# A change to a kernel

A Trainium2 kernel in raw Bass. Each change is traced through the code before it is run; then its result is given, and at the end why.

## The inputs

The reference program's inputs, by name, type and shape:

~~~text
x: float32 [8, 256, 512]
ctx_2048: float32 [8, 256, 512]
mask_BxS2_bk0: bool [8, 256]
g_xattn: float32 [2]
g_ffn: float32 [2]
L0_xattn_QW: float32 [256, 256]
L0_xattn_Qb: float32 [256]
L0_xattn_KW: float32 [256, 256]
L0_xattn_Kb: float32 [256]
L0_xattn_VW: float32 [256, 256]
L0_xattn_Vb: float32 [256]
L0_ffn_gate_weight: float32 [32, 512]
L0_ffn_gate_up_proj: float32 [32, 384, 512]
L0_ffn_down_proj: float32 [32, 512, 192]
L0_ffn_similarity: float32 [32, 32]
L1_ffn_gate_w: float32 [512, 8]
L1_ffn_w1: float32 [8, 512, 256]
L1_ffn_b1: float32 [8, 256]
L1_ffn_w2: float32 [8, 256, 512]
L1_ffn_b2: float32 [8, 512]
L1_ffn_shared_w1: float32 [512, 512]
L1_ffn_shared_b1: float32 [512]
L1_ffn_shared_w2: float32 [512, 512]
L1_ffn_shared_b2: float32 [512]
~~~

## The kernel

This version passes the check below. Parts that the changes do not touch are left out, as marked.

~~~python
import concourse.bass as bass
from concourse import mybir
from concourse.alu_op_type import AluOpType as ALU
from contextlib import ExitStack
F32 = mybir.dt.float32
F16 = mybir.dt.float16
BF16 = mybir.dt.bfloat16
I32 = mybir.dt.int32
U32 = mybir.dt.uint32
U8 = mybir.dt.uint8
ACT = mybir.ActivationFunctionType
AX = mybir.AxisListType
P = 128
NB, S, L = 8, 256, 512
T = NB * S // P
TB = S // P
KC = L // P
EPS = 1e-5
QT = L // P
E0, TOPK, PRIM, F0 = 32, 8, 4, 192
FH = F0 // 2
THRESHOLD = 0.5
ROW = L + E0
# ... lines 24 to 27 left out
NONE = 4096
def at(i, per, k):
    return i * per + k
def flamingo_kernel(nc, x, ctx, ctx_t, mask, gains, w_qkv, b_qkv, gate0, sim, w_up, w_down,
                    gate1, w1, b1, w2, b2, sw1, sb1, sw2, sb2, out):
    es = ExitStack()
    with es:
        def sb(name, shape, dt=F32):
            return es.enter_context(nc.sbuf_tensor(name, shape, dt))
        def sem(name):
            return es.enter_context(nc.semaphore(name))
        x_v = x.rearrange("n (j p) l -> p (n j) l", p=P)
        out_v = out.rearrange("n (j p) l -> p (n j) l", p=P)
        def dram(name, shape):
            return nc.dram_tensor(name, shape, F32, kind="Internal").ap()
# ... lines 43 to 49 left out
        bank = [es.enter_context(nc.psum_tensor(f"bank{i}", [P, 512], F32)) for i in range(8)]
        X = sb("X", [P, T, L])
        XL = sb("XL", [P, T, L])
        xl_flat = XL[:].rearrange("p t l -> p (t l)")
        big = sb("big", [P, 2 * QT * L])
        ident = sb("ident", [P, P])
        eps_t = sb("eps_t", [P, 1])
        gain_in = sb("gain_in", [P, 4])
# ... lines 58 to 61 left out
        W = sb("W", [P, 3, TB, S])
        WB = sb("WB", [P, 3, TB])
        vbg = sb("vbg", [P, TB])
        qkv = sb("qkv", [P, 4 * TB * L])
        qT, kT, C = (qkv[:, k * TB * L:(k + 1) * TB * L].rearrange("p (j l) -> p j l", j=TB) for k in (0, 1, 3))
        v = qkv[:, 2 * TB * L:3 * TB * L].rearrange("p (j e) -> p j e", j=QT)
        attn = big[:, 0:QT * L].rearrange("p (j l) -> p j l", j=QT)
        attnT = big[:, QT * L:].rearrange("p (j l) -> p j l", j=QT)
        negmax = sb("negmax", [P, QT])
        sumexp = sb("sumexp", [P, QT])
        rsum = sb("rsum", [P, QT])
        XN = [sb(f"XN{b}", [P, L]) for b in range(2)]
        XT = [sb(f"XT{b}", [P, KC, P]) for b in range(2)]
        gate0_sb = sb("gate0_sb", [P, KC, E0])
        gate1_sb = sb("gate1_sb", [P, KC, E1])
        simd = sb("simd", [P, P])
        below = sb("below", [P, P], BF16)
        ones_b = sb("ones_b", [P, P], BF16)
        iota_e = sb("iota_e", [P, E0])
        iota_p = sb("iota_p", [P, P, TOPK], F16)
        iota_g = sb("iota_g", [P, G0 + 2, TOPK], F16)
        ones_e = sb("ones_e", [P, E0])
        token1 = sb("token1", [P, T])
        lg = sb("lg", [P, T, E0])
        e32 = sb("e32", [P, T, E0])
        v8 = sb("v8", [P, T, TOPK])
# ... lines 88 to 116 left out
        ended = sb("ended", [E0, G0 + 2], BF16)
# ... lines 118 to 121 left out
        tab = [sb(f"tab{k}", [1, G0 + 2], I32) for k in range(2)]
# ... lines 123 to 125 left out
        XG = [sb(f"XG{b}", [P, ROW]) for b in range(2)]
        gi = [sb(f"gi{b}", [P, 1], I32) for b in range(2)]
        si = [sb(f"si{b}", [P, 1], I32) for b in range(2)]
        XE = sb("XE", [P, KC, P])
# ... lines 130 to 139 left out
        hm = sb("hm", [P, 512])
        hT = sb("hT", [P, KC, P])
        Y = [sb(f"Y{b}", [P, L]) for b in range(2)]
        cw = [sb(f"cw{b}", [P, 1]) for b in range(2)]
        cbuf = sb("cbuf", [P, 2 * TB * L + 2 * KC * S])
        C4 = cbuf[:, 0:2 * TB * L].rearrange("p (b j l) -> p b j l", b=2, j=TB)
        CT = cbuf[:, 2 * TB * L:].rearrange("p (b c m) -> p b c m", b=2, c=KC)
        w1_sb = cbuf[:, 0:2 * KC * F1].rearrange("p (b c f) -> p b c f", b=2, c=KC)
        w2_sb = cbuf[:, 2 * KC * F1:].rearrange("p (b k l) -> p b k l", b=2, k=2)
        mask_u = sb("mask_u", [P, NB, S], U8)
        mmul = qkv[:, 0:NB * S].rearrange("p (n m) -> p n m", n=NB)
        madd = qkv[:, NB * S:].rearrange("p (n m) -> p n m", n=NB)
        vgain = sb("vgain", [P, NB])
        XT4 = big[:, 0:KC * S].rearrange("p (c s) -> p c s", c=KC)
        sc4, attn4, attnT4 = (big[:, KC * S + k * TB * S:KC * S + (k + 1) * TB * S].rearrange("p (j m) -> p j m", j=TB)
                              for k in range(3))
        negmax4 = sb("negmax4", [P, TB])
        sumexp4 = sb("sumexp4", [P, TB])
        rsum4 = sb("rsum4", [P, TB])
        class Log:
            def __init__(self, eng, name):
                self.eng, self.sem, self.n = eng, sem(name), 0
            def __call__(self, ins):
                ins.then_inc(self.sem, 1)
                self.n += 1
            def wait(self):
                self.eng.wait_ge(self.sem, self.n)
# ... lines 167 to 176 left out
        vb_added = sem("vb_added")
        qk_mm, v_mm, s_mm, t_mm, a_mm = (sem(f"{k}_mm") for k in "qk v s t a".split())
        act1 = sem("act1")
        max_ready = sem("max_ready")
        rsum_ok = sem("rsum_ok")
        attn_ready = sem("attn_ready")
        dve1 = sem("dve1")
        st_ok = [sem(f"st_ok{k}") for k in range(4)]
        mv_ok = [sem(f"mv_ok{k}") for k in range(4)]
        x_st = sem("x_st")
        xn2, tr2, xt2, lg2 = sem("xn2"), sem("tr2"), sem("xt2"), sem("lg2")
        row0_st = sem("row0_st")
        exp_in, exp_ok = sem("exp_in"), sem("exp_ok")
        hot_ok, hotT, hotT_ok, simr = sem("hot_ok"), sem("hotT"), sem("hotT_ok"), sem("simr")
        comb_ok = sem("comb_ok")
        comb_st = sem("comb_st")
        chosen_ok, pos_mm = sem("chosen_ok"), sem("pos_mm")
        simr_ok = sem("simr_ok")
        hots_ok = [sem(f"hots_ok{m}") for m in range(2)]
        hots_scaled = [sem(f"hots_scaled{m}") for m in range(2)]
        hots_mm = [sem(f"hots_mm{m}") for m in range(2)]
        ended_ok, tab_mm = sem("ended_ok"), sem("tab_mm")
        lg_ok = sem("lg_ok")
        tab_ok = [sem(f"tab_ok{m}") for m in range(2)]
        lst_ok = sem("lst_ok")
        gathers_begun, adds_begun, pool_done, all_stored = (
            sem(k) for k in "gathers_begun adds_begun pool_done all_stored".split())
        mask_ok, vgain_ok = sem("mask_ok"), sem("vgain_ok")
        c4_in = [sem(f"c4_in{b}") for b in range(2)]
        x3_in = [sem(f"x3_in{q}") for q in range(4)]
        (xn4, x4_mm, xt4, s4_mm, sc_ok, max4, exp4, t4_mm, at4, rs4_ok, r4_mm, dve4) = (
            sem(k) for k in "xn4 x4_mm xt4 s4_mm sc_ok max4 exp4 t4_mm at4 rs4_ok r4_mm dve4".split())
        s_in, b_in, xn5, sb2_ok, sb2_added, yb_ok = (sem(k) for k in "s_in b_in xn5 sb2_ok sb2_added yb_ok".split())
        row1_st = [sem(f"row1_st{b}") for b in range(2)]
        out_st = [sem(f"out_st{b}") for b in range(2)]
        def expert_sems(m, names):
            return {n: sem(f"{n}{m}") for n in names.split()}
        per_tile = "tr_mm xe_ready up_mm hm_ready ht_mm ht_ready down_mm y_ready "
        sparse = per_tile + "wload_a wload_b weights_ready gath_a gath_b gi_ok si_ok cw_ok scattered "
        M0 = expert_sems("0", sparse + "act_ready")
        M1 = expert_sems("1", sparse + "pre_ok")
        MS = expert_sems("_shared", per_tile + "pre_ok")
# ... lines 219 to 224 left out
        def pairs_of(eng, m, gmax):
            return eng.value_load(pairs_i[m][0:1, 0:1], min_val=0, max_val=gmax // 2 - 3) + 3
        @block.sync
        def _(sp):
            def context(n):
                return ctx[bass.ds(n, 1), :, :].rearrange("a (j p) l -> p (a j) l", p=P)
            for q in range(4):
                sp.dma_start(X[:, 4 * q:4 * q + 4, :], x_v[:, 4 * q:4 * q + 4, :]).then_inc(x_in[q], 16)
                if q == 0:
# ... lines 234 to 236 left out
                    sp.dma_start(C, context(0)).then_inc(ctx_in, 16)
            sp.dma_start(gate0_sb[:], gate0).then_inc(r_in, 16)
            sp.dma_start(gate1_sb[:], gate1).then_inc(r_in, 16)
            sp.wait_ge(const_ok, 4)
# ... lines 241 to 250 left out
            for q in range(4):
                sp.wait_ge(xn2, 4 * q + 4)
                sp.dma_start(rows0_v[:, 4 * q:4 * q + 4, 0:L], XL[:, 4 * q:4 * q + 4, :]).then_inc(row0_st, 16)
            sp.wait_ge(comb_ok, 1)
            sp.dma_start(rows0_v[:, :, L:ROW], comb[:]).then_inc(comb_st, 16)
            def load_weights(M, m, n_experts, load):
                def one(e, b, wait):
                    if wait is not None:
                        sp.wait_ge(M["down_mm"], wait)
                    load(e, b, (M["wload_a"], M["wload_b"])[b])
# ... lines 261 to 272 left out
            def load0(e, b, s):
                sp.dma_start(wup[:, b:b + 1, :, :], w_up[bass.ds(e, 1), :, :, :].rearrange("e p c f -> p e c f")).then_inc(s, 16)
                sp.dma_start(wdn[0:FH, b:b + 1, :, :], w_down[bass.ds(e, 1), :, :, :].rearrange("e p k l -> p e k l")).then_inc(s, 16)
            sp.wait_ge(tab_ok[0], 1)
            load_weights(M0, 0, E0, load0)
            def load_ctx4(n, b):
                sp.dma_start(C4[:, b, :, :], context(n)).then_inc(c4_in[b], 16)
                sp.dma_start(CT[:, b:b + 1, :, :], ctx_t[bass.ds(n, 1), :, :, :].rearrange("a p c m -> p a c m")).then_inc(c4_in[b], 16)
# ... lines 281 to 296 left out
            def store_row1(t, b, n):
                sp.wait_ge(xn5, n)
                sp.dma_start(rows1_v[:, bass.ds(t, 1), 0:L],
                             XN[b][:].rearrange("p (a l) -> p a l", a=1)).then_inc(row1_st[b], 16)
            def store_out(t, b, n):
                sp.wait_ge(MS["y_ready"], n)
                sp.dma_start(out_v[:, bass.ds(t, 1), :],
                             Y[b][:].rearrange("p (a l) -> p a l", a=1)).then_inc(out_st[b], 16)
# ... lines 305 to 314 left out
            def load1(e, b, s):
                sp.dma_start(w1_sb[:, b:b + 1, :, :], w1[bass.ds(e, 1), :, :, :].rearrange("e p c f -> p e c f")).then_inc(s, 16)
                sp.dma_start(w2_sb[:, b:b + 1, :, :], w2[bass.ds(e, 1), :, :, :].rearrange("e p k l -> p e k l")).then_inc(s, 16)
# ... lines 318 to 328 left out
        def _(pool):
            pool.memset(ident[:], 0.0).then_inc(const_ok, 1)
            pool.memset(eps_t[:], EPS).then_inc(const_ok, 1)
            pool.memset(ones_b[:], 1.0).then_inc(const_ok, 1)
            pool.memset(simd[:], 0.0).then_inc(const_ok, 1)
            pool.memset(below[:], 1.0).then_inc(const_ok, 1)
# ... lines 335 to 362 left out
            pool.wait_ge(vgain_ok, 1)
            pool.tensor_scalar(mmul, mmul, float(L) ** -0.5, None, ALU.mult).then_inc(mask_ok, 1)
            def experts(M, m, width, rows, dest, gmax):
                pool.wait_ge(lst_ok, m + 1)
                gath = (M["gath_a"], M["gath_b"])
                def gather(g, b, count):
                    pool.tensor_copy(gi[b][:], lst_i[m][:, bass.ds(g, 1)]).then_inc(M["gi_ok"], 1)
                    pool.wait_ge(M["gi_ok"], count)
                    pool.sem_inc(gathers_begun, 1)
                    pool.indirect_dma_start(out=XG[b][:, 0:width], out_offset=None, in_=rows,
                                            in_offset=bass.IndirectOffsetOnAxis(ap=gi[b][:, 0:1], axis=0),
                                            bounds_check=NB * S - 1, oob_is_err=False).then_inc(gath[b], 16)
# ... lines 375 to 377 left out
                def take(g, b, n):
                    pool.wait_ge(M["tr_mm"], n)
                    pool.wait_ge(M["cw_ok"], n)
                    gather(g + 2, b, n + 2)
                def add(g, b, n, added):
                    if added is not None:
                        pool.wait_ge(M["scattered"], added)
                    pool.tensor_copy(si[b][:], lst_i[m][:, bass.ds(g, 1)]).then_inc(M["si_ok"], 1)
                    pool.wait_ge(M["si_ok"], n)
                    pool.wait_ge(M["y_ready"], n + 2)
                    pool.sem_inc(adds_begun, 1)
                    pool.indirect_dma_start(out=dest, out_offset=bass.IndirectOffsetOnAxis(ap=si[b][:, 0:1], axis=0),
                                            in_=Y[b][:], in_offset=None, bounds_check=NB * S - 1,
                                            oob_is_err=False, compute_op=ALU.add).then_inc(M["scattered"], 16)
# ... lines 392 to 403 left out
                for b in range(2):
                    pool.wait_ge(gath[b], at(pairs, 16, 16))
                pool.sem_inc(pool_done, 1)
            pool.wait_ge(row0_st, 16 * 4)
            pool.wait_ge(comb_st, 16)
            pool.wait_ge(x_st, 16 * NB)
            experts(M0, 0, ROW, rows0_d, x2_d, G0)
            pool.wait_ge(sb2_ok, 1)
            with pool.Fori(0, T) as t:
                pool.wait_ge(xn5, at(t, 1, 1))
                pool.tensor_tensor(X[:, bass.ds(t, 1), :], X[:, bass.ds(t, 1), :],
# ... lines 415 to 421 left out
        def _(act):
            act.wait_ge(w_in, 48)
            act.activation(gain[:], gain_in[:], ACT.Tanh).then_inc(gain_ok, 1)
            act.wait_ge(gain_ok, 1)
            act.activation(vbg[:], WB[:, 2, :], ACT.Copy, scale=gain[:, 0:1]).then_inc(vbg_ok, 1)
            act.wait_ge(const_ok, 2)
            def roots(k, lo, hi, count):
                act.wait_ge(mv_ok[k], count)
                act.activation(rstd[k][:, lo:hi, :], mv[k][:, lo:hi, 1:2], ACT.Sqrt,
                               bias=eps_t[:, 0:1]).then_inc(std_ok[k], 1)
            for q in range(4):
                roots(0, 4 * q, 4 * q + 4, 4 * q + 4)
            def project(n):
                for j in range(4):
                    act.wait_ge(qk_mm, at(n, 4, j + 1))
                    dst, b = (qT, 0) if j < 2 else (kT, 1)
                    act.activation(dst[:, j % 2, :], bank[j][:], ACT.Identity,
                                   bias=WB[:, b, j % 2:j % 2 + 1]).then_inc(act1, 1)
            def values(n):
                for j in range(2):
                    act.wait_ge(v_mm, at(n, 2, j + 1))
                    act.activation(v[:, 2 * j:2 * j + 2, :], bank[2 + j][:].rearrange("p (a e) -> p a e", a=2),
                                   ACT.Copy).then_inc(act1, 1)
            def exps(n):
                for j in range(QT):
                    act.wait_ge(max_ready, at(n, QT, j + 1))
                    act.activation(attn[:, j, :], bank[4 + j][:], ACT.Exp, bias=negmax[:, j:j + 1],
                                   accum_out=sumexp[:, j:j + 1]).then_inc(act1, 1)
            project(0)
            values(0)
            exps(0)
            with act.Fori(0, NB - 1) as i:
                project(i + 1)
                values(i + 1)
                exps(i + 1)
            roots(1, 0, T, T)
            def evac2(b, n):
                act.wait_ge(tr2, n)
                act.activation(XT[b][:], bank[b][:].rearrange("p (c q) -> p c q", c=KC), ACT.Copy).then_inc(xt2, 1)
            def evac_logits2(t, b, n):
                act.wait_ge(lg2, n)
                act.activation(lg[:, bass.ds(t, 1), :], bank[4 + b][:, 0:E0].rearrange("p (a e) -> p a e", a=1),
                               ACT.Copy).then_inc(lg_ok, 1)
            act.sem_inc(lg_ok, 2)
            evac2(0, 1)
            with act.Fori(0, T // 2 - 1) as i:
                evac2(1, at(i, 2, 2))
                evac_logits2(i * 2, 0, at(i, 2, 1))
                evac2(0, at(i, 2, 3))
                evac_logits2(i * 2 + 1, 1, at(i, 2, 2))
            evac2(1, T)
            evac_logits2(T - 2, 0, T - 1)
            evac_logits2(T - 1, 1, T)
            act.wait_ge(row0_st, 16 * 4)
            act.wait_ge(exp_in, 2)
            act.activation(e32[:], e32[:], ACT.Exp).then_inc(exp_ok, 1)
            act.activation(e8[:], e8[:], ACT.Exp).then_inc(exp_ok, 1)
            for q in range(4):
                act.wait_ge(hotT, q + 1)
                act.activation(hotT_sb[:, 4 * q:4 * q + 4, :], bank[q][:].rearrange("p (t q) -> p t q", t=4),
                               ACT.Copy).then_inc(hotT_ok, 1)
            for q in range(4):
                act.wait_ge(simr, q + 1)
                act.activation(simr_sb[:, 4 * q:4 * q + 4, :, :],
                               bank[4 + q][:].rearrange("p (t j e) -> p t j e", t=4, j=4),
                               ACT.Copy).then_inc(simr_ok, 1)
            def scale_places(m, K):
                with act.Fori(0, T // 2) as i:
                    for b in range(2):
                        act.wait_ge(hots_ok[m], at(i, 4, 2 * b + 1))
                        act.activation(hot_p[b][:, :, 0:K], hot_p[b][:, :, 0:K], ACT.Copy,
                                       scale=token1[:, bass.ds(i * 2 + b, 1)]).then_inc(hots_scaled[m], 1)
            scale_places(0, TOPK)
            def take_rows(M, n):
                act.wait_ge(M["tr_mm"], n)
                act.activation(XE[:], bank[0][:].rearrange("p (c q) -> p c q", c=KC), ACT.Copy).then_inc(M["xe_ready"], 1)
            def silu(g1):
                act.wait_ge(M0["up_mm"], g1)
                act.activation(sg[:, 0:F0], bank[1][:, 0:F0], ACT.Silu).then_inc(M0["act_ready"], 1)
# ... lines 501 to 511 left out
            def evac4(n):
                for j in range(TB):
                    act.wait_ge(x4_mm, at(n, 2, j + 1))
                    act.activation(XT4[:, :, j * P:(j + 1) * P], bank[j][:].rearrange("p (c q) -> p c q", c=KC),
                                   ACT.Copy).then_inc(xt4, 1)
            def evac_attn4(n):
                act.wait_ge(t4_mm, at(n, 1, 1))
                act.activation(attnT4, bank[2][:].rearrange("p (m s) -> p m s", m=2), ACT.Copy).then_inc(at4, 1)
            def exps4(n):
                for j in range(TB):
                    act.wait_ge(max4, at(n, 2, j + 1))
                    act.activation(attn4[:, j, :], sc4[:, j, :], ACT.Exp, bias=negmax4[:, j:j + 1],
                                   accum_out=sumexp4[:, j:j + 1]).then_inc(exp4, 1)
# ... lines 525 to 533 left out
            def gelu(M, g1, width):
                act.wait_ge(M["pre_ok"], g1)
                act.activation(hm[:, 0:width], sg[:, 0:width], ACT.Gelu).then_inc(M["hm_ready"], 1)
# ... lines 537 to 558 left out
        def _(pe):
            def project(n):
                pe.wait_ge(ctx_in, at(n, 16, 16))
                pe.wait_ge(xl_ready, at(n, 2, 2))
                for j in range(4):
                    w, e = j // 2, j % 2
                    for d in range(TB):
                        rhs = XL[:, bass.ds(n * TB + d, 1), :] if w == 0 else C[:, d, :]
                        mm = pe.matmul(bank[j][:], W[:, w, d, e * P:(e + 1) * P], rhs,
                                       start=(d == 0), stop=(d == TB - 1))
                    mm.then_inc(qk_mm, 1)
            def values(n):
                pe.wait_ge(act1, at(n, 10, 4))
                for lt in range(QT):
                    for d in range(TB):
                        mm = pe.matmul(bank[2 + lt // 2][:, (lt % 2) * S:(lt % 2 + 1) * S],
                                       C[:, d, lt * P:(lt + 1) * P], W[:, 2, d, :],
                                       start=(d == 0), stop=(d == TB - 1))
                    if lt % 2:
                        mm.then_inc(v_mm, 1)
            def scores(n, first):
                for j in range(QT):
                    if not first:
                        pe.wait_ge(dve1, at(n - 1, 6, 6 + j + 1))
                    for e in range(TB):
                        mm = pe.matmul(bank[4 + j][:], qT[:, e, j * P:(j + 1) * P], kT[:, e, :],
                                       start=(e == 0), stop=(e == TB - 1))
                    mm.then_inc(s_mm, 1)
            def transposes(n):
                for j in range(QT):
                    pe.wait_ge(attn_ready, at(n, QT, j + 1))
                    for k in range(QT):
                        mm = pe.transpose(bank[4 + j][:, k * P:(k + 1) * P], attn[:, j, k * P:(k + 1) * P],
                                          ident[:])
                    mm.then_inc(t_mm, 1)
            def apply(n):
                pe.wait_ge(dve1, at(n, 6, 6 + 4))
                for d in range(TB):
                    for k in range(QT):
                        mm = pe.matmul(bank[d][:], v[:, k, d * P:(d + 1) * P], attnT[:, k, :],
                                       start=(k == 0), stop=(k == QT - 1))
                    mm.then_inc(a_mm, 1)
# ... lines 601 to 603 left out
            values(0)
            scores(0, True)
            with pe.Fori(0, NB - 1) as i:
                pe.wait_ge(dve1, at(i, 6, 6))
                pe.wait_ge(act1, at(i, 10, 6))
# ... lines 609 to 613 left out
                scores(i + 1, False)
            transposes(NB - 1)
            pe.wait_ge(dve1, 6 * NB)
            pe.wait_ge(act1, 10 * NB)
            apply(NB - 1)
            def transpose_tile(dst, src, done):
                for c in range(KC):
                    mm = pe.transpose(dst[:, c * P:(c + 1) * P], src[:, c * P:(c + 1) * P], ident[:])
                mm.then_inc(done, 1)
            def tr(t, b, n):
                pe.wait_ge(xn2, n)
                for c in range(KC):
                    mm = pe.transpose(bank[b][:, c * P:(c + 1) * P], XL[:, t, c * P:(c + 1) * P], ident[:])
                mm.then_inc(tr2, 1)
            def logits(b, n):
                pe.wait_ge(xt2, n)
                pe.wait_ge(lg_ok, n)
                for c in range(KC):
                    mm = pe.matmul(bank[4 + b][:, 0:E0], XT[b][:, c, :], gate0_sb[:, c, :],
                                   start=(c == 0), stop=(c == KC - 1))
                mm.then_inc(lg2, 1)
            pe.wait_ge(r_in, 32)
            pe.wait_ge(dve1, 6 * NB + 6)
            tr(0, 0, 1)
            for t in range(T):
                if t + 1 < T:
                    tr(t + 1, (t + 1) % 2, t + 2)
                logits(t % 2, t + 1)
            for t in range(T):
                if t % 4 == 0:
                    pe.wait_ge(hot_ok, t // 4 + 1)
                mm = pe.transpose(bank[t // 4][:, (t % 4) * P:(t % 4 + 1) * P],
                                  hot[:, t, PRIM:TOPK, :].rearrange("p k e -> p (k e)"), ident[:])
                if t % 4 == 3:
                    mm.then_inc(hotT, 1)
            pe.wait_ge(const_ok, 16)
            for t in range(T):
                if t % 4 == 0:
                    pe.wait_ge(hotT_ok, t // 4 + 1)
                mm = pe.matmul(bank[4 + t // 4][:, (t % 4) * P:(t % 4 + 1) * P], hotT_sb[:, t, :], simd[:],
                               start=True, stop=True)
                if t % 4 == 3:
                    mm.then_inc(simr, 1)
            def positions(m, E):
                pe.wait_ge(chosen_ok, m + 1)
                ch = chosen[:, :, 0:E]
                out_pos = bank[0][:, 0:T * E].rearrange("p (t e) -> p t e", t=T)
                pe.matmul(out_pos, below[:], ch, start=True, stop=False)
                for t in range(T - 1):
                    later = T - 1 - t
                    pe.matmul(out_pos[:, t + 1:T, :], ones_b[:],
                              ch[:, t:t + 1, :].to_broadcast([P, later, E]), start=False, stop=False)
                pe.matmul(out_pos, zero_g[:, 0:P], ch, start=False, stop=True)
                for t in range(T):
                    mm = pe.matmul(bank[1][:, 0:E], ones_b[:], ch[:, t, :], start=(t == 0), stop=(t == T - 1))
                mm.then_inc(pos_mm, 1)
            def lists(m, E, K, G):
                pe.wait_ge(ended_ok, m + 1)
                pe.matmul(bank[3][0:1, 0:G + 2], ones_b[0:E, 0:1], ended[0:E, 0:G + 2], start=True,
                          stop=True).then_inc(tab_mm, 1)
                dst = bank[2][:, 0:G + 2]
                pe.sem_inc(hots_mm[m], 2)
                pe.matmul(dst, iota_p[:, :, 0], zero_g[:, 0:G + 2], start=True, stop=False)
                with pe.Fori(0, T // 2) as i:
                    for b in range(2):
                        pe.wait_ge(hots_ok[m], at(i, 4, 2 * b + 2))
                        pe.wait_ge(hots_scaled[m], at(i, 2, b + 1))
                        for k in range(K):
                            mm = pe.matmul(dst, hot_p[b][:, :, k], hot_g[b][:, 0:G + 2, k], start=False, stop=False)
                        mm.then_inc(hots_mm[m], 1)
                pe.matmul(dst, iota_p[:, :, 0], zero_g[:, 0:G + 2], start=False, stop=True).then_inc(hots_mm[m], 1)
            positions(0, E0)
            lists(0, E0, TOPK, G0)
            def down(M, b, ready, free, chunks, size, wd, last_wait):
                pe.wait_ge(M["ht_ready"], ready)
                pe.wait_ge(M["y_ready"], free)
                for k in range(chunks):
                    mm = pe.matmul(bank[3 + b][:], hT[0:size, k, :], wd(k), start=(k == 0), stop=(k == chunks - 1))
                mm.then_inc(M["down_mm"], 1)
            def hidden_transposes(M, n, chunks, size):
                pe.wait_ge(M["hm_ready"], n)
                for k in range(chunks):
                    mm = pe.transpose(bank[2][0:size, k * P:(k + 1) * P], hm[:, k * size:(k + 1) * size], ident[:])
                mm.then_inc(M["ht_mm"], 1)
            def experts(M, m, wu, wd, width, size, gmax):
# ... lines 699 to 702 left out
                def expert_of(g):
                    return pe.value_load(tab[m][0:1, bass.ds(g, 1)], min_val=0, max_val=31)
                def tr(b, n):
                    pe.wait_ge(gath[b], n)
                    transpose_tile(bank[0], XG[b], M["tr_mm"])
                def place(w, e, k):
                    p = bass.ds((e % 2), 1)
                    return w[0:size if w is wd else P, p, k, :]
                def tile(g, b, gcount, i, first, last):
                    e = expert_of(g)
                    pe.wait_ge(M["weights_ready"], e + 1)
                    pe.wait_ge(M["xe_ready"], g + 1)
                    for c in range(KC):
                        mm = pe.matmul(bank[1][:, 0:width], XE[:, c, :], place(wu, e, c), start=(c == 0), stop=(c == KC - 1))
                    mm.then_inc(M["up_mm"], 1)
                    if not last:
                        tr(1 - b, gcount)
                    if not first:
                        ed = expert_of(g - 1)
                        down(M, 1 - b, g, g, 2, size, lambda k: place(wd, ed, k), None)
                    hidden_transposes(M, g + 1, 2, size)
# ... lines 724 to 735 left out
            def tr4(n):
                pe.wait_ge(xn4, at(n, 2, 2))
                for j in range(TB):
                    transpose_tile(bank[j], XN[j], x4_mm)
            def scores4(n, b, cin):
                pe.wait_ge(c4_in[b], cin) if b is not None else None
                pe.wait_ge(xt4, at(n, 2, 2))
                for j in range(TB):
                    for c in range(KC):
                        mm = pe.matmul(bank[5 + j][:, 0:S], XT4[:, c, j * P:(j + 1) * P], CT[:, b, c, :],
                                       start=(c == 0), stop=(c == KC - 1))
                    mm.then_inc(s4_mm, 1)
            def attn_transposes4(n):
                pe.wait_ge(exp4, at(n, 2, 2))
                for j in range(TB):
                    for k in range(2):
                        mm = pe.transpose(bank[2][:, k * S + j * P:k * S + (j + 1) * P],
                                          attn4[:, j, k * P:(k + 1) * P], ident[:])
                mm.then_inc(t4_mm, 1)
            def read4(n, b):
                pe.wait_ge(at4, at(n, 1, 1))
                for j in range(TB):
                    for k in range(2):
                        mm = pe.matmul(bank[3 + j][:], attnT4[:, k, j * P:(j + 1) * P], C4[:, b, k, :],
                                       start=(k == 0), stop=(k == 1))
                    mm.then_inc(r4_mm, 1)
# ... lines 762 to 764 left out
            def step4(n, b, cin):
                tr4(n + 1)
                attn_transposes4(n)
                pe.wait_ge(dve4, at(n, 2, 2))
                read4(n, b)
                scores4(n + 1, 1 - b, cin)
# ... lines 771 to 779 left out
            def tr5(b, n):
                pe.wait_ge(xn5, n)
                transpose_tile(bank[0], XN[b], MS["tr_mm"])
# ... lines 783 to 808 left out
        def _(dve):
# ... lines 810 to 813 left out
            def tile_stats(k, t):
                dve.bn_stats(stats[:, bass.ds(t, 1), :], X[:, bass.ds(t, 1), :]).then_inc(st_ok[k], 1)
            def moments(k, lo, hi):
                dve.wait_ge(st_ok[k], hi)
                for t in range(lo, hi):
                    dve.bn_aggr(mv[k][:, t, :], stats[:, t, :]).then_inc(mv_ok[k], 1)
            def inverse(k, lo, hi, n):
                dve.wait_ge(std_ok[k], n)
                dve.reciprocal(rstd[k][:, lo:hi, :], rstd[k][:, lo:hi, :]).then_inc(rstd_ok[k], 1)
                dve.wait_ge(rstd_ok[k], n)
            def norm(k, dst, t, done):
                dve.tensor_scalar(dst, X[:, bass.ds(t, 1), :], mv[k][:, bass.ds(t, 1), 0:1], rstd[k][:, bass.ds(t, 1), 0:1],
                                  ALU.subtract, ALU.mult).then_inc(done, 1)
# ... lines 827 to 835 left out
            def softmax(n):
                def scale(j):
                    dve.wait_ge(act1, at(n, 10, 7 + j))
                    dve.reciprocal(rsum[:, j:j + 1], sumexp[:, j:j + 1]).then_inc(rsum_ok, 1)
                    dve.wait_ge(rsum_ok, at(n, QT, j + 1))
                    dve.tensor_scalar(attn[:, j, :], attn[:, j, :], rsum[:, j:j + 1], None,
                                      ALU.mult).then_inc(attn_ready, 1)
                for j in range(QT):
                    dve.wait_ge(s_mm, at(n, QT, j + 1))
                    dve.tensor_reduce(negmax[:, j:j + 1], bank[4 + j][:], AX.X, ALU.max,
                                      negate=True).then_inc(max_ready, 1)
                    if j:
                        scale(j - 1)
                scale(QT - 1)
            def outputs(n):
                for j in range(QT):
                    dve.wait_ge(t_mm, at(n, QT, j + 1))
                    dve.tensor_copy(attnT[:, :, j * P:(j + 1) * P],
                                    bank[4 + j][:].rearrange("p (k q) -> p k q", k=QT)).then_inc(dve1, 1)
                for d in range(TB):
                    dve.wait_ge(a_mm, at(n, 2, d + 1))
                    dve.wait_ge(vb_added, at(n, 2, d + 1))
                    xt = X[:, bass.ds(n * TB + d, 1), :]
                    dve.scalar_tensor_tensor(out=xt, in0=bank[d][:].rearrange("p (a l) -> p a l", a=1),
                                             scalar=gain[:, 0:1], in1=xt, op0=ALU.mult, op1=ALU.add).then_inc(dve1, 1)
            def row_stats(k, n, d, own, count):
                dve.wait_ge(own, count)
                tile_stats(k, n * TB + d)
# ... lines 864 to 874 left out
            def xn_tile(k, t, b, done, free_mm, count, stored, scount):
                if free_mm is not None:
                    dve.wait_ge(free_mm, count)
                if stored is not None:
                    dve.wait_ge(stored, scount)
                norm(k, XN[b][:].rearrange("p (a l) -> p a l", a=1), t, done)
            dve.wait_ge(mv_ok[1], T)
            for t in range(T):
                norm(1, XL[:, t:t + 1, :], t, xn2)
            R = Log(dve, "routing_steps")
            def run(ins):
                R(ins)
                R.wait()
# ... lines 888 to 891 left out
            def last(ap, n):
                return ap.unsqueeze(len(ap.shape)).to_broadcast(list(ap.shape) + [n])
            def third(ap, n):
                s = list(ap.shape)
                return ap.unsqueeze(2).to_broadcast([s[0], s[1], n, s[2]])
            dve.wait_ge(const_ok, 15)
            top = v8[:, :, 0:1]
            for q in range(4):
                ts = range(4 * q, 4 * q + 4)
                dve.wait_ge(lg_ok, 2 + 4 * q + 4)
                for t in ts:
                    R(dve.max(v8[:, t, :], lg[:, t, :]))
                R.wait()
                for t in ts:
                    R(dve.max_index(i8[:, t, :], v8[:, t, :], lg[:, t, :]))
                if q == 3:
                    dve.tensor_tensor(e32[:], lg[:], top.to_broadcast([P, T, E0]), ALU.subtract).then_inc(exp_in, 1)
                    dve.tensor_tensor(e8[:], v8[:], top.to_broadcast([P, T, TOPK]), ALU.subtract).then_inc(exp_in, 1)
                R.wait()
# ... lines 911 to 943 left out
            def dispatch(m, E, K, G, hots, room):
# ... lines 945 to 952 left out
                ci, tl, cum, bs = cnt_i[:, 0:E], tiles[:, 0:E], tiles_cum[:, 0:E], base[:, 0:E]
                run(dve.tensor_scalar(ci, bank[1][:, 0:E], float(P - 1), None, ALU.add))
                run(dve.tensor_scalar(ci, ci, 7, None, ALU.arith_shift_right))
                run(dve.tensor_copy(tl, ci))
                run(dve.tensor_tensor_scan(cum, ones_e[:, 0:E], tl, 0.0, ALU.mult, ALU.add))
                run(dve.tensor_tensor(cum_diag[0:E, 0:E], cum[0:E, :], ident[0:E, 0:E], ALU.mult))
                run(dve.tensor_reduce(cum_col[0:E, :], cum_diag[0:E, 0:E], AX.X, ALU.add))
                dve.tensor_scalar(ended[0:E, 0:G + 2], iota_g[0:E, 0:G + 2, 0], cum_col[0:E, 0:1], None,
                                  ALU.is_ge).then_inc(ended_ok, 1)
                run(dve.tensor_scalar(done_i[m][:, 0:E], cum[0:1, :], 1.0, None, ALU.add))
                run(dve.tensor_scalar(pairs_i[m][:], cum[0:1, E - 1:E], 1.0, None, ALU.add))
                run(dve.tensor_scalar(pairs_i[m][:], pairs_i[m][:], 1, None, ALU.arith_shift_right))
                run(dve.tensor_copy(pairs_f[:], pairs_i[m][:]))
                run(dve.tensor_scalar(pairs_i[m][:], pairs_f[:], -3.0, 0.0, ALU.add, ALU.max))
                run(dve.tensor_tensor(bs, cum, tl, ALU.subtract))
                run(dve.tensor_scalar(bs, bs, float(P), None, ALU.mult))
                g = gp[:, :, 0:E]
                run(dve.tensor_tensor(g, bank[0][:, 0:T * E].rearrange("p (t e) -> p t e", t=T),
                                      bs.unsqueeze(1).to_broadcast([P, T, E]), ALU.add))
                run(dve.tensor_tensor(room, hots, third(g, K), ALU.mult))
                dve.wait_ge(tab_mm, m + 1)
                dve.tensor_scalar(tab[m][:, 0:G + 2], bank[3][0:1, 0:G + 2], float(E - 1), None,
                                  ALU.min).then_inc(tab_ok[m], 1)
                s, a = slot[:, :, 0:K], act8[:, :, 0:K]
                run(dve.tensor_reduce(s, room, AX.X, ALU.add))
                run(dve.tensor_scalar(s, s, 1.0, None, ALU.add))
                run(dve.tensor_tensor(s, s, a, ALU.mult))
                run(dve.tensor_scalar(slot_i[:, :, 0:K], s, -1.0, None, ALU.add))
                run(dve.tensor_scalar(part_i[:, :, 0:K], slot_i[:, :, 0:K], P - 1, None, ALU.bitwise_and))
                run(dve.tensor_scalar(slot_i[:, :, 0:K], slot_i[:, :, 0:K], 7, None, ALU.arith_shift_right))
                run(dve.tensor_copy(slot_p[:, :, 0:K], part_i[:, :, 0:K]))
                run(dve.tensor_copy(slot_g[:, :, 0:K], slot_i[:, :, 0:K]))
                with dve.Fori(0, T // 2) as i:
                    for b in range(2):
                        dve.wait_ge(hots_mm[m], at(i, 2, b + 1))
                        for dst, numbers, slots, n in ((hot_p[b], iota_p, slot_p, P), (hot_g[b], iota_g, slot_g, G + 2)):
                            dve.tensor_tensor(dst[:, 0:n, 0:K], numbers[:, 0:n, 0:K],
                                              slots[:, bass.ds(i * 2 + b, 1), 0:K].to_broadcast([P, n, K]),
                                              ALU.is_equal).then_inc(hots_ok[m], 1)
                dve.wait_ge(hots_mm[m], T + 3)
                run(dve.tensor_copy(lst[:, 0:G + 2], bank[2][:, 0:G + 2]))
                run(dve.tensor_scalar(lst2[:, 0:G + 2], lst[:, 0:G + 2], 0.0, float(NONE), ALU.is_equal, ALU.mult))
                dve.scalar_tensor_tensor(out=lst_i[m][:, 0:G + 2], in0=lst[:, 0:G + 2], scalar=-1.0, in1=lst2[:, 0:G + 2],
                                         op0=ALU.add, op1=ALU.add).then_inc(lst_ok, 1)
            dispatch(0, E0, TOPK, G0, hot, wide)
            def hidden_out(M, n, chunks, size):
                dve.wait_ge(M["ht_mm"], n)
                dve.tensor_copy(hT[0:size, 0:chunks, :],
                                bank[2][0:size, 0:chunks * P].rearrange("p (k q) -> p k q", k=chunks)).then_inc(M["ht_ready"], 1)
            def experts(M, m, gmax, size, middle, weighted, n_e, needs_expert):
                pairs = pairs_of(dve, m, gmax)
                gath = (M["gath_a"], M["gath_b"])
                def expert_of(g):
                    return dve.value_load(tab[m][0:1, bass.ds(g, 1)], min_val=0, max_val=n_e - 1)
                def y(g, b, early):
                    ed = expert_of(g) if needs_expert else None
                    dve.wait_ge(M["down_mm"], g + 2)
                    dve.wait_ge(M["cw_ok"], g + 1)
                    if not early:
                        dve.wait_ge(M["scattered"], g * 16 - 16)
                    weighted(g, b, ed)
                def weights(g, b, gcount):
                    e = expert_of(g)
                    dve.wait_ge(gath[b], gcount)
                    dve.wait_ge(M["y_ready"], g + 1)
                    dve.tensor_copy(cw[b][:], XG[b][:, bass.ds(e + L, 1)]).then_inc(M["cw_ok"], 1)
                def tile(g, b, ahead, early=False, first=False):
                    middle(g, expert_of(g) if needs_expert else None)
                    if not first:
                        y(g - 1, 1 - b, early)
                    if ahead is not None:
                        weights(g + 1, 1 - b, ahead)
                    hidden_out(M, g + 1, 2, size)
# ... lines 1026 to 1035 left out
            def middle0(g, e):
                dve.wait_ge(M0["act_ready"], g + 1)
                dve.tensor_tensor(hm[:, 0:F0], bank[1][:, F0:2 * F0], sg[:, 0:F0], ALU.mult).then_inc(M0["hm_ready"], 1)
            def weighted0(g, b, ed):
                dve.tensor_scalar(Y[b][:], bank[3 + b][:], cw[b][:, 0:1], None, ALU.mult).then_inc(M0["y_ready"], 1)
            dve.wait_ge(lst_ok, 1)
            experts(M0, 0, G0, FH, middle0, weighted0, E0, False)
            def stats3(quarters):
                for q in quarters:
                    dve.wait_ge(x3_in[q], 16)
                    for t in range(4 * q, 4 * q + 4):
                        tile_stats(2, t)
                moments(2, 4 * quarters[0], 4 * q + 4)
# ... lines 1049 to 1053 left out
            def norm4(n):
                for j in range(TB):
                    norm(2, XN[j][:].rearrange("p (a l) -> p a l", a=1), n * TB + j, xn4)
            def softmax4(n):
                for j in range(TB):
                    dve.wait_ge(s4_mm, at(n, 2, j + 1))
                    dve.tensor_tensor(sc4[:, j:j + 1, :], bank[5 + j][:, 0:S].rearrange("p (a m) -> p a m", a=1),
                                      mmul[:, bass.ds(n, 1), :], ALU.mult).then_inc(sc_ok, 1)
                    dve.wait_ge(sc_ok, at(n, 4, 2 * j + 1))
                    dve.tensor_tensor(sc4[:, j:j + 1, :], sc4[:, j:j + 1, :], madd[:, bass.ds(n, 1), :],
                                      ALU.add).then_inc(sc_ok, 1)
                    dve.wait_ge(sc_ok, at(n, 4, 2 * j + 2))
                    dve.tensor_reduce(negmax4[:, j:j + 1], sc4[:, j, :], AX.X, ALU.max, negate=True).then_inc(max4, 1)
            def read_out4(n):
                dve.wait_ge(exp4, at(n, 2, 2))
                dve.reciprocal(rsum4[:], sumexp4[:]).then_inc(rs4_ok, 1)
                dve.wait_ge(rs4_ok, at(n, 2, 1))
                dve.tensor_scalar(rsum4[:], rsum4[:], vgain[:, bass.ds(n, 1)], None, ALU.mult).then_inc(rs4_ok, 1)
                dve.wait_ge(rs4_ok, at(n, 2, 2))
                for j in range(TB):
                    dve.wait_ge(r4_mm, at(n, 2, j + 1))
                    xt = X[:, bass.ds(n * TB + j, 1), :]
                    dve.scalar_tensor_tensor(out=xt, in0=bank[3 + j][:].rearrange("p (a l) -> p a l", a=1),
                                             scalar=rsum4[:, j:j + 1], in1=xt, op0=ALU.mult, op1=ALU.add).then_inc(dve4, 1)
            def stats4(n):
                for j in range(TB):
                    row_stats(3, n, j, dve4, at(n, 2, 2 + j + 1))
# ... lines 1081 to 1104 left out
            def y5_tile(g, b, free):
                dve.wait_ge(MS["down_mm"], g + 1)
                dve.wait_ge(sb2_added, g + 1)
                if free is not None:
                    dve.wait_ge(out_st[b], free)
                a1 = "p (a l) -> p a l"
                dve.scalar_tensor_tensor(out=Y[b][:].rearrange(a1, a=1), in0=bank[3 + b][:].rearrange(a1, a=1),
                                         scalar=gain[:, 3:4], in1=X[:, bass.ds(g, 1), :], op0=ALU.mult,
                                         op1=ALU.add).then_inc(MS["y_ready"], 1)
            def tile5(g, b, ahead, first, free):
                dve.wait_ge(MS["up_mm"], g + 1)
                dve.tensor_tensor(sg[:], bank[1][:], sb1_bc, ALU.add).then_inc(MS["pre_ok"], 1)
                if ahead is not None:
                    xn_tile(3, g + 2, b, xn5, MS["tr_mm"], g + 1, row1_st[b], ahead)
                if not first:
                    y5_tile(g - 1, 1 - b, free)
                hidden_out(MS, g + 1, KC, P)
# ... lines 1122 to 1154 left out
            def middle1(g, e):
                dve.wait_ge(M1["up_mm"], g + 1)
                dve.tensor_tensor(sg[:, 0:F1].rearrange("p (a f) -> p a f", a=1),
                                  bank[1][:, 0:F1].rearrange("p (a f) -> p a f", a=1),
                                  b1_bc[:, bass.ds(e, 1), :], ALU.add).then_inc(M1["pre_ok"], 1)
            def weighted1(g, b, ed):
                a1 = "p (a l) -> p a l"
                dve.tensor_tensor(Y[b][:].rearrange(a1, a=1), bank[3 + b][:].rearrange(a1, a=1),
                                  b2_bc[:, bass.ds(ed, 1), :], ALU.add).then_inc(yb_ok, 1)
                dve.wait_ge(yb_ok, g + 1)
                dve.tensor_scalar(Y[b][:], Y[b][:], cw[b][:, 0:1], None, ALU.mult).then_inc(M1["y_ready"], 1)
# ... lines 1166 to 1168 left out
def kernel(**inputs):
# ... lines 1170 to 1173 left out
    def chunks(a, n):
        return a.reshape(n, a.shape[0] // n, a.shape[1]).transpose(1, 0, 2)
# ... lines 1176 to 1194 left out
    aps = {k: nc.dram_tensor(k, v.shape, _mybir.dt.from_np(v.dtype), kind="ExternalInput").ap() for k, v in arrays.items()}
    aps["out"] = nc.dram_tensor("out", (NB, S, L), F32, kind="ExternalOutput").ap()
# ... lines 1197 to 1200 left out
~~~

## The check

Each version is built for the chip and then run in the instruction-level simulator with its race detector on. The run must end, and the outputs must be finite and agree with the reference within bounds. A version can fail by a data race, a semaphore race, a deadlock, NaN or inf, wrong values, a read of memory that it has not written, or a refusal by the build. The simulator fills memory that was never written with NaN and refuses most reads of bytes that still belong to an earlier tile.

## Change 1, to the kernel above

~~~diff
--- before.py
+++ after.py
@@ -71,7 +71,6 @@
         sumexp = sb("sumexp", [P, QT])
         rsum = sb("rsum", [P, QT])
         XN = [sb(f"XN{b}", [P, L]) for b in range(2)]
-        XT = [sb(f"XT{b}", [P, KC, P]) for b in range(2)]
         gate0_sb = sb("gate0_sb", [P, KC, E0])
         gate1_sb = sb("gate1_sb", [P, KC, E1])
         simd = sb("simd", [P, P])
@@ -146,6 +145,8 @@
         CT = cbuf[:, 2 * TB * L:].rearrange("p (b c m) -> p b c m", b=2, c=KC)
         w1_sb = cbuf[:, 0:2 * KC * F1].rearrange("p (b c f) -> p b c f", b=2, c=KC)
         w2_sb = cbuf[:, 2 * KC * F1:].rearrange("p (b k l) -> p b k l", b=2, k=2)
+        XT2 = cbuf[:].rearrange("p (b c q) -> p b c q", b=2, c=KC)
+        lgT = [t[0:E0].rearrange("p c q -> p (c q)") for t in (XE, hT)]
         mask_u = sb("mask_u", [P, NB, S], U8)
         mmul = qkv[:, 0:NB * S].rearrange("p (n m) -> p n m", n=NB)
         madd = qkv[:, NB * S:].rearrange("p (n m) -> p n m", n=NB)
@@ -184,7 +185,7 @@
         st_ok = [sem(f"st_ok{k}") for k in range(4)]
         mv_ok = [sem(f"mv_ok{k}") for k in range(4)]
         x_st = sem("x_st")
-        xn2, tr2, xt2, lg2 = sem("xn2"), sem("tr2"), sem("xt2"), sem("lg2")
+        xn2, tr2, xt2, lgT_mm, lgT_ok, lg_mm, lg_ok = (sem(k) for k in "xn2 tr2 xt2 lgT_mm lgT_ok lg_mm lg_ok".split())
         row0_st = sem("row0_st")
         exp_in, exp_ok = sem("exp_in"), sem("exp_ok")
         hot_ok, hotT, hotT_ok, simr = sem("hot_ok"), sem("hotT"), sem("hotT_ok"), sem("simr")
@@ -196,7 +197,6 @@
         hots_scaled = [sem(f"hots_scaled{m}") for m in range(2)]
         hots_mm = [sem(f"hots_mm{m}") for m in range(2)]
         ended_ok, tab_mm = sem("ended_ok"), sem("tab_mm")
-        lg_ok = sem("lg_ok")
         tab_ok = [sem(f"tab_ok{m}") for m in range(2)]
         lst_ok = sem("lst_ok")
         gathers_begun, adds_begun, pool_done, all_stored = (
@@ -429,8 +429,6 @@
                 act.wait_ge(mv_ok[k], count)
                 act.activation(rstd[k][:, lo:hi, :], mv[k][:, lo:hi, 1:2], ACT.Sqrt,
                                bias=eps_t[:, 0:1]).then_inc(std_ok[k], 1)
-            for q in range(4):
-                roots(0, 4 * q, 4 * q + 4, 4 * q + 4)
             def project(n):
                 for j in range(4):
                     act.wait_ge(qk_mm, at(n, 4, j + 1))
@@ -447,7 +445,10 @@
                     act.wait_ge(max_ready, at(n, QT, j + 1))
                     act.activation(attn[:, j, :], bank[4 + j][:], ACT.Exp, bias=negmax[:, j:j + 1],
                                    accum_out=sumexp[:, j:j + 1]).then_inc(act1, 1)
+            roots(0, 0, 4, 4)
             project(0)
+            for q in range(1, 4):
+                roots(0, 4 * q, 4 * q + 4, 4 * q + 4)
             values(0)
             exps(0)
             with act.Fori(0, NB - 1) as i:
@@ -455,23 +456,21 @@
                 values(i + 1)
                 exps(i + 1)
             roots(1, 0, T, T)
-            def evac2(b, n):
-                act.wait_ge(tr2, n)
-                act.activation(XT[b][:], bank[b][:].rearrange("p (c q) -> p c q", c=KC), ACT.Copy).then_inc(xt2, 1)
-            def evac_logits2(t, b, n):
-                act.wait_ge(lg2, n)
-                act.activation(lg[:, bass.ds(t, 1), :], bank[4 + b][:, 0:E0].rearrange("p (a e) -> p a e", a=1),
-                               ACT.Copy).then_inc(lg_ok, 1)
-            act.sem_inc(lg_ok, 2)
-            evac2(0, 1)
-            with act.Fori(0, T // 2 - 1) as i:
-                evac2(1, at(i, 2, 2))
-                evac_logits2(i * 2, 0, at(i, 2, 1))
-                evac2(0, at(i, 2, 3))
-                evac_logits2(i * 2 + 1, 1, at(i, 2, 2))
-            evac2(1, T)
-            evac_logits2(T - 2, 0, T - 1)
-            evac_logits2(T - 1, 1, T)
+            def evac_logits(m, E, dst, q_dst):
+                def tile(t):
+                    q, j = t // 4, t % 4
+                    act.wait_ge(tr2, m * T + t + 1)
+                    act.activation(q_dst(q)[:, :, j * P:(j + 1) * P], bank[t % 2][:].rearrange("p (c q) -> p c q", c=KC),
+                                   ACT.Copy).then_inc(xt2, 1)
+                def four_logits(q):
+                    act.wait_ge(lgT_mm, m * 4 + q + 1)
+                    act.activation(dst[q % 2][0:E, :], bank[6][0:E, :], ACT.Copy).then_inc(lgT_ok, 1)
+                for t in range(T):
+                    tile(t)
+                    if t % 4 == 3 and t > 3:
+                        four_logits(t // 4 - 1)
+                four_logits(3)
+            evac_logits(0, E0, lgT, lambda q: XT2[:, q % 2])
             act.wait_ge(row0_st, 16 * 4)
             act.wait_ge(exp_in, 2)
             act.activation(e32[:], e32[:], ACT.Exp).then_inc(exp_ok, 1)
@@ -620,25 +619,37 @@
                 for c in range(KC):
                     mm = pe.transpose(dst[:, c * P:(c + 1) * P], src[:, c * P:(c + 1) * P], ident[:])
                 mm.then_inc(done, 1)
-            def tr(t, b, n):
-                pe.wait_ge(xn2, n)
-                for c in range(KC):
-                    mm = pe.transpose(bank[b][:, c * P:(c + 1) * P], XL[:, t, c * P:(c + 1) * P], ident[:])
-                mm.then_inc(tr2, 1)
-            def logits(b, n):
-                pe.wait_ge(xt2, n)
-                pe.wait_ge(lg_ok, n)
-                for c in range(KC):
-                    mm = pe.matmul(bank[4 + b][:, 0:E0], XT[b][:, c, :], gate0_sb[:, c, :],
-                                   start=(c == 0), stop=(c == KC - 1))
-                mm.then_inc(lg2, 1)
+            def tile_logits(m, E, gate, src, src_ok, xt_of):
+                def tr(t):
+                    pe.wait_ge(src_ok, t + 1)
+                    pe.wait_ge(xt2, m * T + t - 1) if m * T + t > 1 else None
+                    for c in range(KC):
+                        mm = pe.transpose(bank[t % 2][:, c * P:(c + 1) * P], src(t)[:, c * P:(c + 1) * P], ident[:])
+                    mm.then_inc(tr2, 1)
+                def logits(q):
+                    pe.wait_ge(xt2, m * T + 4 * q + 4)
+                    pe.wait_ge(lgT_ok, m * 4 + q) if m * 4 + q else None
+                    for c in range(KC):
+                        mm = pe.matmul(bank[6][0:E, :], gate[:, c, :], xt_of(q)[:, c, :],
+                                       start=(c == 0), stop=(c == KC - 1))
+                    mm.then_inc(lgT_mm, 1)
+                def back(q):
+                    pe.wait_ge(lgT_ok, m * 4 + q + 1)
+                    pe.wait_ge(lg_ok, m * 4 + q - 1) if m * 4 + q > 1 else None
+                    for j in range(4):
+                        mm = pe.transpose(bank[7 - q % 2 * 2][:, j * E:(j + 1) * E],
+                                          lgT[q % 2][0:E, j * P:(j + 1) * P], ident[0:E, 0:E])
+                    mm.then_inc(lg_mm, 1)
+                for q in range(4):
+                    for t in range(4 * q, 4 * q + 4):
+                        tr(t)
+                    if q:
+                        back(q - 1)
+                    logits(q)
+                back(3)
             pe.wait_ge(r_in, 32)
             pe.wait_ge(dve1, 6 * NB + 6)
-            tr(0, 0, 1)
-            for t in range(T):
-                if t + 1 < T:
-                    tr(t + 1, (t + 1) % 2, t + 2)
-                logits(t % 2, t + 1)
+            tile_logits(0, E0, gate0_sb, lambda t: XL[:, t, :], xn2, lambda q: XT2[:, q % 2])
             for t in range(T):
                 if t % 4 == 0:
                     pe.wait_ge(hot_ok, t // 4 + 1)
@@ -669,7 +680,7 @@
                 mm.then_inc(pos_mm, 1)
             def lists(m, E, K, G):
                 pe.wait_ge(ended_ok, m + 1)
-                pe.matmul(bank[3][0:1, 0:G + 2], ones_b[0:E, 0:1], ended[0:E, 0:G + 2], start=True,
+                pe.matmul(bank[7][0:1, 0:G + 2], ones_b[0:E, 0:1], ended[0:E, 0:G + 2], start=True,
                           stop=True).then_inc(tab_mm, 1)
                 dst = bank[2][:, 0:G + 2]
                 pe.sem_inc(hots_mm[m], 2)
@@ -898,7 +909,10 @@
             top = v8[:, :, 0:1]
             for q in range(4):
                 ts = range(4 * q, 4 * q + 4)
-                dve.wait_ge(lg_ok, 2 + 4 * q + 4)
+                dve.wait_ge(lg_mm, q + 1)
+                dve.tensor_copy(lg[:, 4 * q:4 * q + 4, :],
+                                bank[7 - q % 2 * 2][:, 0:4 * E0].rearrange("p (t e) -> p t e", t=4)).then_inc(lg_ok, 1)
+                dve.wait_ge(lg_ok, q + 1)
                 for t in ts:
                     R(dve.max(v8[:, t, :], lg[:, t, :]))
                 R.wait()
@@ -971,7 +985,7 @@
                                       bs.unsqueeze(1).to_broadcast([P, T, E]), ALU.add))
                 run(dve.tensor_tensor(room, hots, third(g, K), ALU.mult))
                 dve.wait_ge(tab_mm, m + 1)
-                dve.tensor_scalar(tab[m][:, 0:G + 2], bank[3][0:1, 0:G + 2], float(E - 1), None,
+                dve.tensor_scalar(tab[m][:, 0:G + 2], bank[7][0:1, 0:G + 2], float(E - 1), None,
                                   ALU.min).then_inc(tab_ok[m], 1)
                 s, a = slot[:, :, 0:K], act8[:, :, 0:K]
                 run(dve.tensor_reduce(s, room, AX.X, ALU.add))
~~~

### Trace

1. Hunks in order.
- `XT` (two `[P, KC, P]` buffers) is removed.
- `XT2` becomes a view of `cbuf`. `lgT` becomes views of partitions 0 to 31 of `XE` and `hT`.
- Semaphores `lgT_mm`, `lgT_ok` and `lg_mm` are added, `lg2` is removed, and `lg_ok` is declared earlier.
- ACT `roots(0, ...)`: quarter 0 stays before `project(0)`, quarters 1 to 3 follow it.
- ACT `evac_logits` replaces `evac2` and `evac_logits2`, and `act.sem_inc(lg_ok, 2)` goes.
- PE `tile_logits` uses banks 0, 1, 6, 7 and 5.
- `lists` and `dispatch` move the table from bank 3 to bank 7.
- DVE copies logits out of bank 7 or 5 into `lg`.

2. Shapes. `cbuf` has 2·2·512 + 2·4·256 = 4096 columns, so `b=2, c=4` gives q=512 and `XT2[:, b]` is `[128, 4, 512]`. Tile j of a quarter fills columns j·128 to j·128+127 of every c, and four tiles fill it. `lgT` entries are `[32, 512]`. `XE` and `hT` are created above the new lines. Space falls by 4 KiB per partition.

3. Operand legality. `logits` has stationary `gate0_sb[:, c, :]` `[128, 32]`, moving `[128, 512]` and output `bank[6][0:32, :]`. That is 512 fp32 columns, exactly one bank, the limit that the Trainium skill's PSUM page sets. `back` transposes `[32, 128]` with `ident[0:32, 0:32]` into `[128, 32]` at column j·32, ending at column 128. ACT and DVE may read PSUM and they write fp32 to SBUF. All are legal.

4. Accumulation bits. Does another start in bank 6 break the sum over c? Only `logits` writes it here, with start at c=0 and stop at c=3, and no other group is open in it. The four transposes of `back` share a bank, but nothing accumulates there.

5. Banks 0 and 1. `tr(0)` and `tr(1)` wait only for `xn2`, after `dve1` at `6 * NB + 6`, which covers the DVE reads of the attention outputs. `tr(2)` waits `xt2 >= 1`, so tile 0 has left bank 0. `tr(9)` waits 8, so tile 7 has left bank 1. `tr(15)` waits 14, so tile 13 has left bank 1. Exact throughout.

6. `XT2` reuse. Tile 8 writes half 0 while `logits(0)` might still read it? On ACT, tile 8 follows `four_logits(0)`, run after tile 7, which waits `lgT_mm >= 1`, the completion of `logits(0)`. Tile 12 follows `four_logits(1)`, which waits 2. `logits(q)` waits `xt2 >= 4q+4`, so all four tiles are written before the read.

7. Bank 6 and `lgT`. `logits(1)` waits `lgT_ok >= 1`, the evacuation of quarter 0; `logits(3)` waits 3. `four_logits(2)` overwrites `lgT[0]`, which `back(0)` reads. It waits `lgT_mm >= 3`, posted by `logits(2)`, which PE issues after `back(1)` and so after `back(0)`. The Trainium skill's TensorE page says matmuls start and complete in program order, so the reader is finished.

8. Banks 7 and 5. Quarters 0 to 3 use 7, 5, 7, 5. `back(2)` waits `lg_ok >= 1`, the DVE copy out of bank 7. `back(3)` waits 2, the copy out of bank 5. Quarters 0 and 1 follow the attention work that `dve1` covers.

9. A cycle between PE and ACT? PE runs tr 0–3 and logits(0), then tr 4–7, needing `xt2` of at most 6. ACT runs tiles 0–7, then `four_logits(0)`, whose `lgT_mm = 1` is already issued. PE `back(0)` then gets `lgT_ok = 1`. Middle: tr 8–11, tiles 8–11, `four_logits(1)`, `back(1)`, `logits(2)`. End: ACT after tile 15 does `four_logits(2)`, PE does `back(2)` and `logits(3)`, ACT does `four_logits(3)`, PE does `back(3)`. DVE queues all `xn2` norms before its first `lg_mm` wait, so it holds up no `tr`; its copies of quarters 0 and 1, for which `back(2)` and `back(3)` wait, need `lg_mm` only up to 2, from `back(0)` and `back(1)`. The chain drains.

10. DVE `lg`. Each copy increments `lg_ok`, and DVE waits `lg_ok >= q + 1` before `max`. That wait is required, because the Vector page warns that the pipeline drain does not make a same-engine read-after-write safe. At q=3 the `e32` subtraction reads all of `lg` after `lg_ok = 4`. With the ACT offset of 2 gone, the counts start at zero and DVE is the only visible incrementer, so no wait can be met by another source.

11. Handover to the next phases. Hot transposes into banks 0 and 1 follow `logits(3)`, which waited `xt2 >= 16`. `simr` writes banks 4 to 7: it needs `hotT_ok`, which ACT posts after `exp_in >= 2`, which DVE posts after the last `lg` copy. Banks 5, 6 and 7 are free by then.

12. Aliases afterwards. `XE` is rewritten by `take_rows` after `tr_mm`, a later PE instruction than `back(3)`. `hT` is rewritten after `ht_mm`, likewise. An earlier use of `cbuf` in left-out lines cannot be seen. None is printed.

13. Table in bank 7. For m=0 its earlier contents are `simr` quarter 3, which ACT copies to `simr_sb` with `simr_ok`. `ended_ok` comes after the chosen experts, whose DVE lines are left out but use the similarities. Reader and writer agree: both name bank 7, joined by `tab_mm`. For m=1 the printed work uses banks 0 to 4, and 5 and 6 in phase 4. Gate-1 logits code is left out, so its bank is not known.

14. `roots` move. ACT now holds quarters 1 to 3 behind `qk_mm` 1 to 4. PE `project(0)` needs `xl_ready >= 2`, that is tiles 0 and 1, which need only `std_ok[0] = 1` from quarter 0. A cycle exists only if DVE waits for a later quarter's `std_ok` before norming tiles 0 and 1. Those DVE lines are left out. `inverse` takes `lo, hi, n` and waits its own quarter's `n`, a shape that fits quarter-by-quarter work. `values(0)` and the `act1` counts are unchanged.

15. Removed names. No printed line still uses `XT` or `lg2`; left-out lines cannot be checked.

16. Weighing. Every printed new access has a closing wait. The riskiest is the reuse of `lgT[0]` by `four_logits(2)`, closed by `act.wait_ge(lgT_mm, m * 4 + q + 1)` together with PE order. What remains is the unseen DVE order behind the `roots` move (a hang if it gathers all quarters first) and unseen phase-5 users of bank 7 or `lg_ok`. The forecast is a pass.

Verdict before the run: it passes the check (chance of passing: 79 in 100).

### Result

The version passed the check.

## Why change 1 passed

A near version failed with a data race:

~~~text
PsumBankConflict: PSUM bank conflict (core 0): PE WRITE(bank7) and the earlier DVE READ(bank7) both use PSUM bank 7, partitions 0-31, and nothing orders them: the earlier instruction is DVE instruction #248 and engine PE is only synchronized with DVE instructions through #241.
Prior Instruction I-3084 : DVE TensorCopy wait:S[lg_mm]>=1 out=[dt.float32@lg_set:[[512, 128], [1, 128]]] in=[dt.float32@bank7_set:[[512, 128], [1, 128]]]  update:S[routing_steps]++1
[cut]
~~~

From that version to this one:

~~~diff
--- before.py
+++ after.py
@@ -186,5 +186,5 @@
         mv_ok = [sem(f"mv_ok{k}") for k in range(4)]
         x_st = sem("x_st")
-        xn2, tr2, xt2, lgT_mm, lgT_ok, lg_mm = (sem(k) for k in "xn2 tr2 xt2 lgT_mm lgT_ok lg_mm".split())
+        xn2, tr2, xt2, lgT_mm, lgT_ok, lg_mm, lg_ok = (sem(k) for k in "xn2 tr2 xt2 lgT_mm lgT_ok lg_mm lg_ok".split())
         row0_st = sem("row0_st")
         exp_in, exp_ok = sem("exp_in"), sem("exp_ok")
@@ -636,6 +636,7 @@
                 def back(q):
                     pe.wait_ge(lgT_ok, m * 4 + q + 1)
+                    pe.wait_ge(lg_ok, m * 4 + q - 1) if m * 4 + q > 1 else None
                     for j in range(4):
-                        mm = pe.transpose(bank[7][:, (4 * q + j) * E:(4 * q + j + 1) * E],
+                        mm = pe.transpose(bank[7 - q % 2 * 2][:, j * E:(j + 1) * E],
                                           lgT[q % 2][0:E, j * P:(j + 1) * P], ident[0:E, 0:E])
                     mm.then_inc(lg_mm, 1)
@@ -910,6 +911,7 @@
                 ts = range(4 * q, 4 * q + 4)
                 dve.wait_ge(lg_mm, q + 1)
-                run(dve.tensor_copy(lg[:, 4 * q:4 * q + 4, :],
-                                    bank[7][:, q * P:(q + 1) * P].rearrange("p (t e) -> p t e", t=4)))
+                dve.tensor_copy(lg[:, 4 * q:4 * q + 4, :],
+                                bank[7 - q % 2 * 2][:, 0:4 * E0].rearrange("p (t e) -> p t e", t=4)).then_inc(lg_ok, 1)
+                dve.wait_ge(lg_ok, q + 1)
                 for t in ts:
                     R(dve.max(v8[:, t, :], lg[:, t, :]))
~~~

The easiest place to break is the hand-over of logits from PE to DVE. `back(q)` transposes into a bank that DVE may still be copying into `lg`.

In the near version all four quarters went into `bank[7]`, at columns `(4 * q + j) * E`. The DVE copy incremented only `routing_steps`, on which no printed PE line waits. The message names the DVE copy with `wait:S[lg_mm]>=1`, instruction #248, so it is quarter 0's. PE was synchronized with DVE only through #241. The PE instruction is cut; likely it is a transpose of `back(1)`, which had only the `lgT_ok` wait, given by ACT.

The rule is in the message (same PSUM bank, partitions 0-31, nothing orders them) and in the Trainium skill's PSUM page: a TensorE write collides with another engine's read per bank and quadrant, even at disjoint columns. On a chip that page expects `PSUM_COLLISION` (not run).

Here `bank[7 - q % 2 * 2]` puts quarters 0 and 2 in bank 7 and quarters 1 and 3 in bank 5. `back(1)` needs no wait on `lg_ok` (it keeps its `lgT_ok` wait), since it writes bank 5 and the copy of quarter 0 reads bank 7. `back(2)` waits `lg_ok` at 1, the copy of quarter 0; `back(3)` waits at 2, the copy of quarter 1. DVE increments `lg_ok` on each copy and waits for it before `dve.max`.

The trace in hindsight. The forecast was right. Step 8 decided it: quarters in banks 7, 5, 7, 5, with `back(2)` waiting `lg_ok >= 1` and `back(3)` waiting 2. It did not cite the bank-and-quadrant rule behind those waits; the near version's message supplies it. Step 16 named the reuse of `lgT[0]` as riskiest, a place where the near version's lines do not differ; its closing there holds.



Steps 12, 13, 14 and 15 rested partly on left-out lines. The pass settles in the simulator the order behind the moved `roots`, the later users of bank 7 and any earlier use of `cbuf`, and in the build any left-out use of the removed names.

To carry over. When transposes for several groups of tiles go into one PSUM bank and quadrant that another engine drains group by group, check that PE waits for the drain or writes another bank or quadrant; disjoint columns do not separate them.
